# Folding the block inversion of the next chunk into its preparation generator, with new pacing weights for the interleave

A Trainium2 kernel in Tile, reviewed for correctness before it was run.

## The reference

~~~python
import numpy as np
import jax
import jax.numpy as jnp
def _softmax(x, axis=-1):
    return jax.nn.softmax(x, axis=axis)
def _gelu(x):
    return jax.nn.gelu(x, approximate=True)
def _silu(x):
    return jax.nn.silu(x)
def _sigmoid(x):
    return jax.nn.sigmoid(x)
def _layernorm(x, axis=-1, eps=1e-05):
    m = jnp.mean(x, axis=axis, keepdims=True)
    v = jnp.var(x, axis=axis, keepdims=True)
    return (x - m) / jnp.sqrt(v + eps)
def _scatter_add(tgt, idx, src, axis=0):
    return tgt.at[idx].add(src)
def _segment_sum(src, seg, n):
    return jax.ops.segment_sum(src, seg, n)
kernel_name = 'mk_seq_postln_d1_jaxref_r2_3c4de4'
def setup_inputs(seed: int=0):
    np.random.seed(seed)
    _w = jnp.asarray
    def _L0_attn_setup():
        import jax, jax.numpy as jnp
        import numpy as np
        B, S, D_IN, D_H = (8, 1024, 512, 512)
        LR = 0.01
        key = jax.random.key(seed)
        ks = jax.random.split(key, 6)
        return {'in_seq': jax.random.normal(ks[0], (B, S, D_IN), jnp.float32), 'theta_K': jax.random.normal(ks[1], (D_H, D_IN), jnp.float32) * 0.02, 'theta_V': jax.random.normal(ks[2], (D_H, D_IN), jnp.float32) * 0.02, 'theta_Q': jax.random.normal(ks[3], (D_H, D_IN), jnp.float32) * 0.02, 'W0': jax.random.normal(ks[4], (D_H, D_H), jnp.float32) * 0.02, 'b0': jnp.zeros((D_H,), jnp.float32)}
    _L0_attn_in = _L0_attn_setup()
    def _L0_ffn_setup():
        import jax, jax.numpy as jnp
        import numpy as np
        E = 8
        K = 2
        key = jax.random.key(seed)
        ks = jax.random.split(key, 8)
        B, T, d = (4, 1024, 512)
        h = 4 * d // E
        s = 0.02
        X = jax.random.normal(ks[0], (B, T, d), jnp.float32)
        routing_W = jax.random.normal(ks[1], (E, d), jnp.float32) * s
        expert_bias = jnp.zeros((E,), jnp.float32)
        sW1 = jax.random.normal(ks[2], (d, h), jnp.float32) * s
        sb1 = jnp.zeros((h,), jnp.float32)
        sW2 = jax.random.normal(ks[3], (h, d), jnp.float32) * s
        sb2 = jnp.zeros((d,), jnp.float32)
        rW1 = jax.random.normal(ks[4], (E, d, h), jnp.float32) * s
        rb1 = jnp.zeros((E, h), jnp.float32)
        rW2 = jax.random.normal(ks[5], (E, h, d), jnp.float32) * s
        rb2 = jnp.zeros((E, d), jnp.float32)
        return dict(X=X, routing_W=routing_W, expert_bias=expert_bias, sW1=sW1, sb1=sb1, sW2=sW2, sb2=sb2, rW1=rW1, rb1=rb1, rW2=rW2, rb2=rb2)
    _L0_ffn_in = _L0_ffn_setup()
    _d = {'L0_attn_in_seq': _L0_attn_in['in_seq'], 'L0_attn_theta_K': _L0_attn_in['theta_K'], 'L0_attn_theta_V': _L0_attn_in['theta_V'], 'L0_attn_theta_Q': _L0_attn_in['theta_Q'], 'L0_attn_W0': _L0_attn_in['W0'], 'L0_attn_b0': _L0_attn_in['b0'], 'L0_ffn_routing_W': _L0_ffn_in['routing_W'], 'L0_ffn_expert_bias': _L0_ffn_in['expert_bias'], 'L0_ffn_sW1': _L0_ffn_in['sW1'], 'L0_ffn_sb1': _L0_ffn_in['sb1'], 'L0_ffn_sW2': _L0_ffn_in['sW2'], 'L0_ffn_sb2': _L0_ffn_in['sb2'], 'L0_ffn_rW1': _L0_ffn_in['rW1'], 'L0_ffn_rb1': _L0_ffn_in['rb1'], 'L0_ffn_rW2': _L0_ffn_in['rW2'], 'L0_ffn_rb2': _L0_ffn_in['rb2']}
    _x0 = _d['L0_attn_in_seq']
    _d['L0_attn_in_seq'] = jax.random.normal(jax.random.fold_in(jax.random.key(seed), 1), (2, 4096, 512), dtype=_x0.dtype)
    del _x0
    return _d
def reference(L0_attn_in_seq, L0_attn_theta_K, L0_attn_theta_V, L0_attn_theta_Q, L0_attn_W0, L0_attn_b0, L0_ffn_routing_W, L0_ffn_expert_bias, L0_ffn_sW1, L0_ffn_sb1, L0_ffn_sW2, L0_ffn_sb2, L0_ffn_rW1, L0_ffn_rb1, L0_ffn_rW2, L0_ffn_rb2):
    def _L0_attn_ref(in_seq, theta_K, theta_V, theta_Q, W0, b0):
        import jax, jax.numpy as jnp
        import numpy as np
        B, S, D_IN, D_H = (8, 1024, 512, 512)
        LR = 0.01
        d_h = W0.shape[0]
        K = jnp.einsum('bsd,ed->bse', in_seq, theta_K)
        V = jnp.einsum('bsd,ed->bse', in_seq, theta_V)
        Q = jnp.einsum('bsd,ed->bse', in_seq, theta_Q)
        def step(carry, kvq):
            W, b = carry
            k, v, q = kvq
            pred = W @ k + b
            g = 2.0 / d_h * (pred - v)
            W = W - LR * jnp.outer(g, k)
            b = b - LR * g
            out = W @ q + b
            return ((W, b), out)
        def run_seq(k_s, v_s, q_s):
            _, ys = jax.lax.scan(step, (W0, b0), (k_s, v_s, q_s))
            return ys
        return jax.vmap(run_seq)(K, V, Q)
    def _L0_ffn_ref(X, routing_W, expert_bias, sW1, sb1, sW2, sb2, rW1, rb1, rW2, rb2):
        import jax, jax.numpy as jnp
        import numpy as np
        E = 8
        K = 2
        B, T, d = X.shape
        shared = jax.nn.silu(X @ sW1 + sb1) @ sW2 + sb2
        logits = jnp.einsum('btd,ed->bte', X, routing_W) + expert_bias
        activation = jnp.sqrt(jax.nn.softplus(logits))
        top_vals, top_idx = jax.lax.top_k(activation, K)
        combine = jnp.sum(jax.nn.one_hot(top_idx, E, dtype=X.dtype) * top_vals[..., None], axis=-2)
        Xf = X.reshape(-1, d)
        cf = combine.reshape(-1, E)
        hdn = jax.nn.silu(jnp.einsum('nd,edh->enh', Xf, rW1) + rb1[:, None, :])
        y = jnp.einsum('enh,ehd->end', hdn, rW2) + rb2[:, None, :]
        routed = jnp.einsum('ne,end->nd', cf, y).reshape(B, T, d)
        return shared + routed
    x = L0_attn_in_seq
    x = _layernorm(x + _L0_attn_ref(x, L0_attn_theta_K, L0_attn_theta_V, L0_attn_theta_Q, L0_attn_W0, L0_attn_b0), axis=-1)
    x = _layernorm(x + _L0_ffn_ref(x, L0_ffn_routing_W, L0_ffn_expert_bias, L0_ffn_sW1, L0_ffn_sb1, L0_ffn_sW2, L0_ffn_sb2, L0_ffn_rW1, L0_ffn_rb1, L0_ffn_rW2, L0_ffn_rb2), axis=-1)
    return x
_drawn_inputs = setup_inputs
def setup_inputs(seed=0):
    import zlib
    import numpy as np
    out = dict(_drawn_inputs(seed))
    spreads = {'L0_attn_b0': (0.0, 0.1),
     'L0_ffn_expert_bias': (0.0, 0.1),
     'L0_ffn_sb1': (0.0, 0.506),
     'L0_ffn_sb2': (0.0, 0.1),
     'L0_ffn_rb1': (0.0, 0.324),
     'L0_ffn_rb2': (0.0, 0.1)}
    factors = {'L0_attn_theta_K': 3.154, 'L0_attn_theta_V': 3.217}
    for name, (base, spread) in spreads.items():
        noise = np.random.default_rng([zlib.crc32(name.encode()), seed]).standard_normal(out[name].shape)
        drawn = base * np.exp(spread * noise) if base else spread * noise
        out[name] = jnp.asarray(drawn.astype(out[name].dtype))
    for name, factor in factors.items():
        out[name] = (out[name] * factor).astype(out[name].dtype)
    return out
~~~

## The kernel before

This version passed the check below.

~~~python
from contextlib import ExitStack
import concourse.bass as bass
import concourse.tile as tile
from concourse import mybir
from concourse.masks import make_identity
from concourse._compat import with_exitstack
F32 = mybir.dt.float32
BF16 = mybir.dt.bfloat16
I32 = mybir.dt.int32
AF = mybir.ActivationFunctionType
ALU = mybir.AluOpType
AX = mybir.AxisListType
P = 128
LR = 0.01
EPS = 1e-5
SB = 32
HB = SB // 2
NB = P // SB
K = 2
GROUPS = (23, 8)
NW = 3
KQ_PACE, X_PACE, C_PACE = 1.0, 0.5, 5.0
PREP, INVERT = 12.0, 95.0
SKIP = 1 << 20
PSUM = bass.MemoryType.PSUM
def interleave(parts):
    live = [[0.0, total, gen] for total, gen in parts]
    while live:
        part = min(live, key=lambda p: p[0] / p[1])
        try:
            part[0] += next(part[2])
        except StopIteration:
            live.remove(part)
def part_of(gen, amount):
    done = 0.0
    while done < amount:
        try:
            n = next(gen)
        except StopIteration:
            return
        done += n
        yield n
def tile_order(n):
    starts = [0]
    for i in range(NW - 1):
        starts.append(starts[-1] + len(range(i, n, NW)))
    return [starts[k % NW] + k // NW for k in range(n)]
def held(gen, amount):
    yield amount
    yield from gen
@with_exitstack
def postln_block(ctx: ExitStack, tc: tile.TileContext, x, xT, thK, thV, thQ, w0, b0, masks, blk,
                 unit, order, rw, eb, w1s, b1s, w2s, b2s, b2e, wcat, out):
    nc = tc.nc
    B, S, D = x.shape
    NCH = S // P
    DC = D // P
    E = rw.shape[1]
    HF = w1s.shape[1]
    HC = HF // P
    T = B * P
    O2, OB1, OB2 = DC * HF, DC * HF + HC * D, DC * HF + HC * D + HC
    WROW = OB2 + D
    assert sum(GROUPS) == NCH - 1 and wcat.shape[1] == WROW
    BETA = 2.0 * LR / D
    const = ctx.enter_context(tc.tile_pool(name="const", bufs=1))
    xtp = ctx.enter_context(tc.tile_pool(name="xtp", bufs=2))
    xp = ctx.enter_context(tc.tile_pool(name="xp", bufs=3))
    kqp = ctx.enter_context(tc.tile_pool(name="kqp", bufs=2))
    prepp = ctx.enter_context(tc.tile_pool(name="prepp", bufs=2))
    stepp = ctx.enter_context(tc.tile_pool(name="stepp", bufs=2))
    ytp = ctx.enter_context(tc.tile_pool(name="ytp", bufs=1))
    hp = ctx.enter_context(tc.tile_pool(name="hp", bufs=1))
    gp = ctx.enter_context(tc.tile_pool(name="gp", bufs=2))
    cp = ctx.enter_context(tc.tile_pool(name="cp", bufs=2))
    plp = ctx.enter_context(tc.tile_pool(name="plp", bufs=1))
    sm = ctx.enter_context(tc.tile_pool(name="sm", bufs=2))
    invp = ctx.enter_context(tc.tile_pool(name="invp", bufs=1))
    dram = ctx.enter_context(tc.tile_pool(name="dram", bufs=2, space=bass.MemoryType.DRAM))
    ps_p = ctx.enter_context(tc.tile_pool(name="ps_p", bufs=2, space=PSUM))
    ps_s = ctx.enter_context(tc.tile_pool(name="ps_s", bufs=3, space=PSUM))
    ps_f = ctx.enter_context(tc.tile_pool(name="ps_f", bufs=3, space=PSUM))
    xT_t, x_t = {}, {}
    def load_xT(c):
        xT_t[c] = xtp.tile([P, DC, B, P], F32, tag="xT", name=f"xT_{c}")
        nc.sync.dma_start(out=xT_t[c], in_=xT[c])
    def load_x(c):
        x_t[c] = xp.tile([P, B, D], F32, tag="x", name=f"x_{c}")
        nc.sync.dma_start(out=x_t[c],
                          in_=x[:, c * P:(c + 1) * P, :].rearrange("s p d -> p s d"))
    load_xT(0)
    def weight(src, name):
        t = const.tile([P, DC, D], F32, tag=name, name=name)
        nc.sync.dma_start(out=t, in_=src.rearrange("(c p) e -> p c e", p=P))
        return t
    thK_sb = weight(thK, "thK")
    thQ_sb = weight(thQ, "thQ")
    ident = const.tile([P, P], F32, tag="ident", name="ident")
    make_identity(nc, ident)
    ones = const.tile([P, P], F32, tag="ones", name="ones")
    nc.gpsimd.memset(ones, 1.0)
    mask = const.tile([P, 2, P], F32, tag="mask", name="mask")
    nc.sync.dma_start(out=mask, in_=masks)
    blk_sb = const.tile([P, NB], F32, tag="blk", name="blk")
    nc.sync.dma_start(out=blk_sb, in_=blk)
    unit_sb = const.tile([P, 2, SB], F32, tag="unit", name="unit")
    nc.sync.dma_start(out=unit_sb, in_=unit)
    load_xT(1)
    nthV_sb = weight(thV, "thV")
    nc.scalar.mul(nthV_sb, nthV_sb, -1.0)
    W = []
    brep = []
    for s in range(B):
        W.append(weight(w0, f"W{s}"))
        bt = const.tile([P, D], F32, tag=f"brep{s}", name=f"brep{s}")
        nc.sync.dma_start(out=bt, in_=b0.partition_broadcast(P))
        brep.append(bt)
    load_x(0)
    load_x(1)
    rw_sb = const.tile([P, DC, E], F32, tag="rw", name="rw")
    nc.sync.dma_start(out=rw_sb, in_=rw.rearrange("(c p) e -> p c e", p=P))
    eb_sb = const.tile([P, E], F32, tag="eb", name="eb")
    nc.sync.dma_start(out=eb_sb, in_=eb.partition_broadcast(P))
    b1_sb = const.tile([P, HC], F32, tag="b1", name="b1")
    nc.sync.dma_start(out=b1_sb, in_=b1s)
    b2_sb = const.tile([P, D], F32, tag="b2", name="b2")
    nc.sync.dma_start(out=b2_sb, in_=b2s.partition_broadcast(P))
    b1e_sb = const.tile([P, E, HC], F32, tag="b1e", name="b1e")
    nc.sync.dma_start(out=b1e_sb, in_=wcat[:, OB1:OB2].rearrange("(e p) h -> p e h", p=P))
    w1_sb = const.tile([P, DC, HF], F32, tag="w1", name="w1")
    nc.sync.dma_start(out=w1_sb, in_=w1s.rearrange("(c p) h -> p c h", p=P))
    w2_sb = const.tile([P, HC, D], F32, tag="w2", name="w2")
    nc.sync.dma_start(out=w2_sb, in_=w2s.rearrange("(c p) d -> p c d", p=P))
    wbuf = []
    for i in range(NW):
        wbuf.append(const.tile([P, WROW], F32, tag=f"wb{i}", name=f"wb{i}"))
    lower = const.tile([P, E, E], F32, tag="lower", name="lower")
    nc.vector.memset(lower, 0.0)
    for e in range(1, E):
        nc.vector.memset(lower[:, e, 0:e], 1.0)
    def counted(name, n, step, base=0, per_partition=0):
        i = plp.tile([P, n], I32, tag="iota", name=f"i_{name}")
        nc.gpsimd.iota(i, pattern=[[step, n]], base=base, channel_multiplier=per_partition)
        t = const.tile([P, n], F32, tag=name, name=name)
        nc.vector.tensor_copy(t, i)
        return t
    NGM = max(GROUPS)
    NTM = K * B * NGM + E - 1
    row_p = counted("row_p", 1, 0, 0, 1)
    time_p = const.tile([P, len(GROUPS)], F32, tag="time_p", name="time_p")
    nc.sync.dma_start(out=time_p, in_=order[:, 0:P].rearrange("g p -> p g"))
    by_128 = counted("by_128", B * NGM, P)
    code = counted("code", B * NGM, P, 0, 1)
    kk = const.tile([P, K, E], F32, tag="kk", name="kk")
    for k in range(K):
        nc.vector.memset(kk[:, k, :], float(k))
    before = const.tile([P, P], BF16, tag="before", name="before")
    nc.vector.tensor_tensor(before, mask[:, 1, :], ident, ALU.subtract)
    ones16 = const.tile([P, P], BF16, tag="ones16", name="ones16")
    nc.vector.memset(ones16, 1.0)
    class Group:
        def __init__(self, g, c0, n):
            self.g, self.c0, self.n = g, c0, n
            self.rows = n * T
            self.cap = self.rows
            self.tiles = K * self.rows // P + E - 1
            self.order = tile_order(self.tiles)
        def begin(self):
            g = self.g
            def d(tag, shape):
                return dram.tile(shape, F32, tag=f"{tag}{g}", name=f"{tag}{g}", bufs=1)
            self.y, self.base = d("gy", [self.rows, D]), d("gb", [self.rows, D])
            self.tables = [d(f"gt{i}", [E * self.cap, 1]) for i in range(B * K)]
            self.ex = d("ge", [self.tiles * P, D])
            zero = plp.tile([P, E * self.cap // P], F32, tag="big", name=f"zero{g}")
            nc.vector.memset(zero, 0.0)
            for table in self.tables:
                nc.sync.dma_start(out=table.rearrange("(p n) o -> p (n o)", p=P), in_=zero)
            def t(tag, shape, dt=F32):
                return plp.tile(shape, dt, tag=f"{tag}{g}", name=f"{tag}{g}")
            i = plp.tile([P, E], I32, tag="iota", name=f"i_first{g}")
            nc.gpsimd.iota(i, pattern=[[self.cap, E]], base=0, channel_multiplier=0)
            self.first = t("first", [P, E])
            nc.vector.tensor_copy(self.first, i)
            self.next = t("next", [P, E])
            nc.vector.tensor_copy(self.next, self.first)
            self.cw = t("cw", [P, self.n, B, K])
            self.row = t("row", [P, self.n, B, K])
            self.widx = t("widx", [P, self.tiles], I32)
            self.gidx = t("gidx", [P, self.tiles], I32)
            self.sidx = t("sidx", [P, self.n, B, K], I32)
    groups, of_step = [], {}
    for g, n in enumerate(GROUPS):
        groups.append(Group(g, sum(GROUPS[:g]), n))
        for i in range(n):
            of_step[groups[g].c0 + i] = groups[g]
    def layernorm(t, tag, c, s, scalar=False):
        st = sm.tile([P, 6], F32, tag=tag + "st", name=f"{tag}st_{c}_{s}")
        nc.vector.bn_stats(st, t[:, s, :])
        mv = sm.tile([P, 2], F32, tag=tag + "mv", name=f"{tag}mv_{c}_{s}", bufs=3)
        nc.vector.bn_aggr(mv, st)
        rstd = sm.tile([P, 1], F32, tag=tag + "rs", name=f"{tag}rs_{c}_{s}", bufs=3)
        nc.vector.tensor_scalar(rstd, mv[:, 1:2], EPS, None, ALU.add)
        nc.scalar.activation(rstd, rstd, AF.Sqrt)
        yield
        nc.vector.reciprocal(rstd, rstd)
        if scalar:
            shift = sm.tile([P, 1], F32, tag=tag + "sh", name=f"{tag}sh_{c}_{s}")
            nc.vector.tensor_scalar(shift, mv[:, 0:1], rstd, -1.0, ALU.mult, ALU.mult)
            nc.scalar.activation(t[:, s, :], t[:, s, :], AF.Identity, bias=shift, scale=rstd)
        else:
            nc.vector.tensor_scalar(t[:, s, :], t[:, s, :], mv[:, 0:1], rstd,
                                    ALU.subtract, ALU.mult)
        yield
    prepared = {}
    def prep(c):
        xt = xT_t[c]
        KQ = kqp.tile([P, DC, B, 2, P], F32, tag="kq", name=f"kq_{c}")
        for j, th in enumerate((thK_sb, thQ_sb)):
            for ec in range(0, DC, 2):
                ps = ps_p.tile([P, 2, B, P], F32, tag="pp", name=f"pkq_{c}_{j}_{ec}")
                for i in range(2):
                    for dc in range(DC):
                        nc.tensor.matmul(
                            ps[:, i].rearrange("p s t -> p (s t)"),
                            th[:, dc, (ec + i) * P:(ec + i + 1) * P],
                            xt[:, dc].rearrange("p s t -> p (s t)"),
                            start=(dc == 0), stop=(dc == DC - 1))
                    yield KQ_PACE
                for i in range(2):
                    nc.scalar.copy(KQ[:, ec + i, :, j, :], ps[:, i])
        A1 = prepp.tile([P, B, P], F32, tag="A1", name=f"A1_{c}", bufs=1)
        AQ = prepp.tile([P, B, P], F32, tag="AQ", name=f"AQ_{c}")
        for s in range(B):
            ps = ps_p.tile([P, 2, P], F32, tag="pp", name=f"pa_{c}_{s}")
            for ec in range(DC):
                nc.tensor.matmul(ps.rearrange("p j t -> p (j t)"), KQ[:, ec, s, 0, :],
                                 KQ[:, ec, s].rearrange("p j t -> p (j t)"),
                                 start=(ec == 0), stop=(ec == DC - 1))
            nc.vector.tensor_scalar(A1[:, s, :], ps[:, 0, :], 1.0, -BETA, ALU.add, ALU.mult)
            nc.vector.scalar_tensor_tensor(AQ[:, s, :], ps[:, 1, :], 1.0, mask[:, 1, :],
                                           ALU.add, ALU.mult)
            yield KQ_PACE
        dL = dram.tile([NB, B, SB, SB], F32, tag="dL", name=f"dL_{c}")
        for q in range(NB):
            r = slice(q * SB, (q + 1) * SB)
            nc.sync.dma_start(out=dL[q].rearrange("s i j -> i s j"), in_=A1[r, :, r])
        M = A1
        nc.gpsimd.tensor_tensor(M, A1, mask[:, 0:1, :].broadcast_to([P, B, P]), ALU.mult)
        L = invp.tile([P, SB, SB], F32, tag="L", name=f"L_{c}")
        for q in range(NB):
            nc.sync.dma_start(
                out=L[q * SB:(q + 1) * SB].rearrange("p i j -> p (i j)"),
                in_=dL[q].rearrange("s i j -> s (i j)")[None].broadcast_to([HB, B, SB * SB]))
        X = invp.tile([P, 2, SB], F32, tag="X", name=f"X_{c}")
        nc.gpsimd.tensor_copy(X, unit_sb)
        prepared[c] = KQ, AQ, M, L, X
    def invert(c):
        M, L, X = prepared[c][2:]
        for j in range(SB - 1):
            for h in range(2):
                if j >= h * HB:
                    nc.vector.scalar_tensor_tensor(X[:, h, j + 1:], L[:, j + 1:, j],
                                                   X[:, h, j:j + 1], X[:, h, j + 1:],
                                                   ALU.mult, ALU.add)
            if j % 2 == 1 or j >= HB:
                yield X_PACE
        dX = dram.tile([NB, 2, HB * B, SB], F32, tag="dX", name=f"dX_{c}")
        for q in range(NB):
            nc.sync.dma_start(out=dX[q].rearrange("h p i -> p h i"), in_=X[q * SB:(q + 1) * SB])
        CT = invp.tile([P, B, SB], F32, tag="CT", name=f"CT_{c}")
        nc.sync.dma_start(out=CT, in_=dX.rearrange("q h (k s) i -> (q h k) s i", s=B))
        yield C_PACE
        C = invp.tile([P, B, SB], F32, tag="C", name=f"C_{c}")
        nc.vector.transpose(C.rearrange("p s j -> p (s j)"), CT.rearrange("p s j -> p (s j)"))
        DD = []
        for n, t in (("D", C), ("DT", CT)):
            d = prepp.tile([P, B, NB, SB], F32, tag=n, name=f"{n}_{c}", bufs=1)
            nc.vector.tensor_tensor(d, t[:, :, None, :].broadcast_to([P, B, NB, SB]),
                                    blk_sb[:, None, :, None].broadcast_to([P, B, NB, SB]),
                                    ALU.mult)
            DD.append(d.rearrange("p s q j -> p s (q j)"))
        prepared[c] = *prepared[c][:2], M, DD[0], DD[1]
        yield 1.0
    def join(c):
        M, D_, DT = prepared.pop(c)[2:]
        ps = ps_p.tile([P, B, P], F32, tag="pp", name=f"pn_{c}")
        for s in range(B):
            nc.tensor.matmul(ps[:, s, :], M[:, s, :], D_[:, s, :], start=True, stop=True)
        N = prepp.tile([P, B, P], F32, tag="N", name=f"N_{c}", bufs=1)
        nc.scalar.copy(N, ps)
        yield None
        Z = DT
        for l in range(1, NB):
            ps = ps_p.tile([P, B, P], F32, tag="pp", name=f"pz_{c}_{l}")
            for s in range(B):
                nc.tensor.matmul(ps[:, s, :], N[:, s, :], Z[:, s, :], start=True, stop=True)
            Z = prepp.tile([P, B, P], F32, tag="Z", name=f"Z_{c}_{l}", bufs=2)
            nc.vector.tensor_tensor(Z, ps, DT, ALU.add)
            yield Z
    normed = {}
    def step(c):
        KQ, AQ = prepared[c][:2]
        xt, xc = xT_t.pop(c), x_t.pop(c)
        y = xc
        R, F, K, norm = [], [], [], []
        for s in range(B):
            ps = ps_s.tile([P, D], F32, tag="ps", name=f"pr_{c}_{s}")
            for dc in range(DC):
                nc.tensor.matmul(ps, xt[:, dc, s, :], nthV_sb[:, dc, :],
                                 start=(dc == 0), stop=False)
                if dc % 2 == 1:
                    if s > 0:
                        Y = next(levels)
                    yield 2.0
            for ec in range(DC):
                nc.tensor.matmul(ps, KQ[:, ec, s, 0, :], W[s][:, ec, :],
                                 start=False, stop=(ec == DC - 1))
                if ec == 1:
                    if s > 0:
                        Y = next(levels)
                    yield 2.0
            r = stepp.tile([P, D], F32, tag="R", name=f"R_{c}_{s}")
            nc.vector.tensor_tensor(r, ps, brep[s], ALU.add)
            R.append(r)
            nc.gpsimd.tensor_tensor(xc[:, s, :], xc[:, s, :], brep[s], ALU.add)
            if s == 0:
                levels = join(c)
            else:
                Y = next(levels)
            yield 2.5
        for s in range(B):
            ps = ps_s.tile([P, DC, P], F32, tag="ps", name=f"pk_{c}_{s}")
            for ec in range(DC):
                nc.tensor.transpose(ps[:, ec, :], KQ[:, ec, s, 0, :], ident)
            k = stepp.tile([P, DC, P], F32, tag="K", name=f"K_{c}_{s}")
            nc.scalar.copy(k, ps)
            K.append(k)
        yield 2.0
        for s in range(B):
            ps = ps_s.tile([P, D], F32, tag="ps", name=f"pe_{c}_{s}")
            nc.tensor.matmul(ps, Y[:, s, :], R[s], start=True, stop=True)
            f = stepp.tile([P, D], F32, tag="F", name=f"F_{c}_{s}")
            nc.scalar.mul(f, ps, -BETA)
            F.append(f)
            yield 1.0
        for s in range(B):
            ps = ps_s.tile([P, D], F32, tag="ps", name=f"po_{c}_{s}")
            for ec in range(DC):
                nc.tensor.matmul(ps, KQ[:, ec, s, 1, :], W[s][:, ec, :],
                                 start=(ec == 0), stop=False)
                if ec == 1:
                    yield 2.0
            nc.tensor.matmul(ps, AQ[:, s, :], F[s], start=False, stop=True)
            nc.vector.tensor_tensor(y[:, s, :], ps, xc[:, s, :], ALU.add)
            yield 3.0
            for ec in range(DC):
                ps = ps_s.tile([P, D], F32, tag="ps", name=f"pw_{c}_{s}_{ec}")
                nc.tensor.matmul(ps, K[s][:, ec, :], F[s], start=True, stop=True)
                nc.vector.tensor_tensor(W[s][:, ec, :], ps, W[s][:, ec, :], ALU.add)
                yield 1.0
            ps = ps_s.tile([P, D], F32, tag="ps", name=f"pb_{c}_{s}")
            nc.tensor.matmul(ps, ones, F[s], start=True, stop=True)
            nc.vector.tensor_tensor(brep[s], ps, brep[s], ALU.add)
            yield 1.0
            norm.append(layernorm(y, "a", c, s))
            next(norm[s])
            if s == B - 1:
                next(norm[0])
            yield 0.1
        normed[c] = y, norm[B - 1]
    def router(c, yT):
        def small(tag, shape=(P, B, E), bufs=1):
            return sm.tile(list(shape), F32, tag=tag, name=f"{tag}_{c}", bufs=bufs)
        ps = ps_f.tile([P, B, E], F32, tag="pf", name=f"pl_{c}")
        for s in range(B):
            for dc in range(DC):
                nc.tensor.matmul(ps[:, s, :], yT[:, dc, s, :], rw_sb[:, dc, :],
                                 start=(dc == 0), stop=(dc == DC - 1))
        lg = small("lg")
        nc.vector.tensor_tensor(lg, ps, eb_sb[:, None, :].broadcast_to([P, B, E]), ALU.add)
        u = small("u")
        nc.vector.scalar_tensor_tensor(u, lg, -1.0, lg, ALU.mult, ALU.min)
        nc.scalar.activation(u, u, AF.Exp)
        yield
        w = small("w")
        nc.vector.tensor_scalar(w, u, 1.0, None, ALU.add)
        lnw = small("lnw")
        nc.scalar.activation(lnw, w, AF.Ln)
        rank = small("rank")
        full = [P, B, E, E]
        other = lg[:, :, None, :].broadcast_to(full)
        own = lg[:, :, :, None].broadcast_to(full)
        gt = small("gt", full)
        nc.vector.tensor_tensor(gt, other, own, ALU.is_gt)
        eq = small("eq", full)
        nc.vector.tensor_tensor(eq, other, own, ALU.is_equal)
        nc.vector.tensor_tensor(eq, eq, lower[:, None].broadcast_to(full), ALU.mult)
        nc.vector.tensor_tensor(gt, gt, eq, ALU.add)
        nc.vector.tensor_reduce(rank, gt, AX.X, ALU.add)
        yield
        wm = small("wm")
        nc.vector.tensor_scalar(wm, w, -1.0, None, ALU.add)
        z = small("z")
        nc.vector.tensor_scalar(z, wm, 0.0, None, ALU.is_equal)
        nc.vector.tensor_tensor(lnw, lnw, z, ALU.add)
        nc.vector.tensor_tensor(wm, wm, z, ALU.add)
        nc.vector.reciprocal(wm, wm)
        nc.vector.tensor_tensor(lnw, lnw, wm, ALU.mult)
        nc.vector.tensor_tensor(lnw, lnw, u, ALU.mult)
        act = small("act")
        nc.vector.scalar_tensor_tensor(act, lg, 0.0, lnw, ALU.max, ALU.add)
        nc.scalar.activation(act, act, AF.Sqrt)
        if c not in of_step:
            nc.vector.scalar_tensor_tensor(act, rank, K - 0.5, act, ALU.is_lt, ALU.mult)
            yield act
            return
        gr = of_step[c]
        j = c - gr.c0
        chosen = sm.tile([P, B, E], BF16, tag="chosen", name=f"chosen_{c}")
        nc.vector.tensor_scalar(chosen, rank, K - 0.5, None, ALU.is_lt)
        sel = small("sel", (P, B, K, E))
        full = [P, B, K, E]
        nc.vector.tensor_tensor(sel, rank[:, :, None, :].broadcast_to(full),
                                kk[:, None, :, :].broadcast_to(full), ALU.is_equal)
        yield
        ps = ps_f.tile([P, 2, B, E], F32, tag="pf", name=f"pq_{c}")
        for s in range(B):
            nc.tensor.matmul(ps[:, 0, s], before, chosen[:, s], start=True, stop=(s == 0))
            for r in range(s):
                nc.tensor.matmul(ps[:, 0, s], ones16, chosen[:, r], start=False,
                                 stop=(r == s - 1))
        for s in range(B):
            nc.tensor.matmul(ps[:, 1, 0], ones16, chosen[:, s], start=(s == 0),
                             stop=(s == B - 1))
        yield
        place = small("place")
        nc.vector.tensor_tensor(place, ps[:, 0],
                                gr.next[:, None, :].broadcast_to([P, B, E]), ALU.add)
        nc.vector.tensor_tensor(gr.next, ps[:, 1, 0], gr.next, ALU.add)
        for what, to in ((place, gr.row), (act, gr.cw)):
            v = small("selv", (P, B, K, E))
            nc.vector.tensor_tensor(v, sel, what[:, :, None, :].broadcast_to(full), ALU.mult)
            nc.vector.tensor_reduce(to[:, j], v, AX.X, ALU.add)
        ri = sm.tile([P, B, K], I32, tag="ri", name=f"ri_{c}")
        nc.vector.tensor_copy(ri, gr.row[:, j])
        for s in range(B):
            for k in range(K):
                nc.gpsimd.indirect_dma_start(
                    out=gr.tables[s * K + k],
                    out_offset=bass.IndirectOffsetOnAxis(ap=ri[:, s, k:k + 1], axis=0),
                    in_=code[:, j * B + s:j * B + s + 1], in_offset=None,
                    bounds_check=E * gr.cap - 1, oob_is_err=False)
    def shared(c):
        gr = of_step.get(c)
        if gr and c == gr.c0:
            gr.begin()
        y, norm = normed.pop(c)
        next(norm)
        yield 1.5
        yT = ytp.tile([P, DC, B, P], F32, tag="yT", name=f"yT_{c}")
        for dc in range(0, DC, 2):
            ps = ps_f.tile([P, 2, B, P], F32, tag="pf", name=f"pt_{c}_{dc}")
            for s in range(B):
                for i in range(2):
                    nc.tensor.transpose(ps[:, i, s, :], y[:, s, (dc + i) * P:(dc + i + 1) * P],
                                        ident)
            nc.scalar.copy(yT[:, dc:dc + 2].rearrange("p i s t -> p (i s t)"),
                           ps.rearrange("p i s t -> p (i s t)"))
        if gr:
            rows = slice((c - gr.c0) * T, (c - gr.c0 + 1) * T)
            nc.sync.dma_start(out=gr.y[rows].rearrange("(s p) d -> p s d", p=P), in_=y)
        yield 1.0
        routing = router(c, yT)
        next(routing)
        yield 1.5
        for s in range(B):
            nc.gpsimd.tensor_tensor(y[:, s, :], y[:, s, :], b2_sb, ALU.add)
        ps = ps_f.tile([P, HC, T], F32, tag="pf", name=f"ph_{c}")
        h = hp.tile([P, HC, B, P], F32, tag="h", name=f"h_{c}")
        for hc in range(HC):
            cf = next(routing)
            for dc in range(DC):
                nc.tensor.matmul(ps[:, hc, :], w1_sb[:, dc, hc * P:(hc + 1) * P],
                                 yT[:, dc].rearrange("p s t -> p (s t)"),
                                 start=(dc == 0), stop=(dc == DC - 1))
            nc.scalar.activation(h[:, hc].rearrange("p s t -> p (s t)"), ps[:, hc, :],
                                 AF.Silu, bias=b1_sb[:, hc:hc + 1])
            yield 2.0
        next(routing, None)
        yield 0.5
        if not gr:
            ps = ps_f.tile([E, B, P], F32, tag="pf", name=f"pct_{c}")
            for s in range(B):
                nc.tensor.transpose(ps[:, s, :], cf[:, s, :], ident)
            cfT = stepp.tile([E, B, P], F32, tag="K", name=f"cfT_{c}")
            nc.scalar.copy(cfT, ps)
            b2e_sb = stepp.tile([E, D], F32, tag="K", name="b2e")
            nc.sync.dma_start(out=b2e_sb, in_=b2e)
            yield 1.0
        for s in range(B):
            ps = ps_f.tile([P, D], F32, tag="pf", name=f"py_{c}_{s}")
            for hc in range(HC):
                nc.tensor.matmul(ps, h[:, hc, s, :], w2_sb[:, hc, :], start=(hc == 0),
                                 stop=(hc == HC - 1 and gr is not None))
            if not gr:
                nc.tensor.matmul(ps, cfT[:, s, :], b2e_sb, start=False, stop=True)
            nc.vector.tensor_tensor(y[:, s, :], ps, y[:, s, :], ALU.add)
            if s == B - 1:
                next(routing, None)
            yield 2.0
        if not gr:
            last.extend((y, yT, cf))
            return
        nc.sync.dma_start(out=gr.base[rows].rearrange("(s p) d -> p s d", p=P), in_=y)
        if c == gr.c0 + gr.n - 1:
            yield from plan(gr)
    last, dense_w = [], []
    def dense_weights(n):
        for _ in range(n):
            e = len(dense_w)
            if e < 2 + 1 + B:
                t = (thK_sb, thQ_sb, nthV_sb, *W)[e].rearrange("p c d -> p (c d)")
            elif e == E - 1:
                t = wbuf[0][:, 0:OB1]
            else:
                t = kqp.tile([P, DC * D], F32, tag="kq", name=f"wd_{e}")
            nc.sync.dma_start(out=t, in_=wcat[e * P:(e + 1) * P, 0:OB1])
            dense_w.append(t)
    def dense(c):
        y, yT, cf = last
        h_e = {}
        for e in range(E + 1):
            if e < E:
                w = dense_w[e]
                h_e[e] = stepp.tile([P, HC, T], F32, tag="F", name=f"hd_{e}")
                for hc in range(HC):
                    ps = ps_f.tile([P, T], F32, tag="pf", name=f"pd_{e}_{hc}")
                    for dc in range(DC):
                        nc.tensor.matmul(ps, w[:, dc * HF + hc * P:dc * HF + (hc + 1) * P],
                                         yT[:, dc].rearrange("p s t -> p (s t)"),
                                         start=(dc == 0), stop=(dc == DC - 1))
                    nc.scalar.activation(h_e[e][:, hc, :], ps, AF.Silu,
                                         bias=b1e_sb[:, e, hc:hc + 1])
                    yield 2.0
            if e > 0:
                w, h = dense_w[e - 1], h_e.pop(e - 1)
                for s in range(B):
                    ps = ps_s.tile([P, D], F32, tag="ps", name=f"pyd_{e}_{s}")
                    for hc in range(HC):
                        nc.tensor.matmul(ps, h[:, hc, s * P:(s + 1) * P],
                                         w[:, O2 + hc * D:O2 + (hc + 1) * D],
                                         start=(hc == 0), stop=(hc == HC - 1))
                    nc.vector.scalar_tensor_tensor(y[:, s, :], ps, cf[:, s, e - 1:e], y[:, s, :],
                                                   ALU.mult, ALU.add)
                    if e == E:
                        for _ in layernorm(y, "d", c, s, scalar=True):
                            pass
                        nc.sync.dma_start(out=out[s, c * P:(c + 1) * P, :], in_=y[:, s, :])
                    yield 2.0
    def plan(gr):
        NT, CAP, g = gr.tiles, gr.cap, gr.g
        def tmp(tag, shape, name=None, dt=F32):
            return plp.tile(shape, dt, tag=tag, name=f"{name or tag}_{g}")
        by_time = tmp("has", [P, NT], "by_time")
        nc.sync.dma_start(out=by_time, in_=order[g, 0:NT].partition_broadcast(P))
        count = tmp("count", [P, E])
        nc.vector.tensor_tensor(count, gr.next, gr.first, ALU.subtract)
        full = [P, E, CAP // P]
        more = tmp("big", full, "more")
        nc.vector.tensor_tensor(more, by_128[:, None, 0:CAP // P].broadcast_to(full),
                                count[:, :, None].broadcast_to(full), ALU.is_lt)
        tiles = tmp("tiles", [P, E])
        nc.vector.tensor_reduce(tiles, more, AX.X, ALU.add)
        low = tmp("low", [P, E, E])
        nc.vector.tensor_tensor(low, lower, tiles[:, None, :].broadcast_to([P, E, E]), ALU.mult)
        upto = tmp("upto", [P, E])
        nc.vector.tensor_reduce(upto, low, AX.X, ALU.add)
        nc.vector.tensor_tensor(upto, upto, tiles, ALU.add)
        past = tmp("past", [P, E])
        nc.vector.tensor_scalar(past, upto, time_p[:, g:g + 1], None, ALU.is_le)
        r = tmp("r", [P, 2])
        nc.vector.tensor_reduce(r[:, 0:1], past, AX.X, ALU.add)
        nc.vector.tensor_tensor(past, past, tiles, ALU.mult)
        nc.vector.tensor_reduce(r[:, 1:2], past, AX.X, ALU.add)
        nc.vector.scalar_tensor_tensor(r[:, 0:1], r[:, 0:1], float(CAP // P), time_p[:, g:g + 1],
                                       ALU.mult, ALU.add)
        nc.vector.tensor_tensor(r[:, 0:1], r[:, 0:1], r[:, 1:2], ALU.subtract)
        nc.vector.tensor_scalar(r[:, 0:1], r[:, 0:1], float(E * CAP // P - 1), None, ALU.min)
        r32 = tmp("r32", [P, 1], dt=I32)
        nc.vector.tensor_copy(r32, r[:, 0:1])
        yield 0.2
        wr = tmp("wr", [P, NT])
        half = (NT + 1) // 2
        for i in range(0, NT, half):
            r = slice(i, min(i + half, NT))
            full = [P, r.stop - r.start, E]
            over = tmp("big", full, f"over{i}")
            nc.vector.tensor_tensor(over, by_time[:, r, None].broadcast_to(full),
                                    upto[:, None, :].broadcast_to(full), ALU.is_ge)
            nc.vector.tensor_reduce(wr[:, r], over, AX.X, ALU.add)
        nc.vector.tensor_scalar(wr, wr, float(E - 1), float(P), ALU.min, ALU.mult)
        nc.vector.tensor_scalar(wr, wr, row_p, None, ALU.add)
        has = tmp("has", [P, NT - NW])
        nc.vector.tensor_tensor(has, wr[:, NW:], wr[:, :NT - NW], ALU.is_equal)
        nc.vector.tensor_copy(gr.widx[:, 0:NW], wr[:, 0:NW])
        nc.vector.scalar_tensor_tensor(gr.widx[:, NW:], has, float(SKIP), wr[:, NW:],
                                       ALU.mult, ALU.add)
        step = tmp("step", [P, E - 1])
        nc.vector.tensor_scalar(step, tiles[:, 0:E - 1], float(P), float(-CAP),
                                ALU.mult, ALU.add)
        n = gr.n * B * K
        full = [P, n, E - 1]
        rows = gr.row.rearrange("p n s k -> p (n s k)")
        adj = tmp("big", full, "adj")
        nc.vector.tensor_tensor(adj, rows[:, :, None].broadcast_to(full),
                                gr.first[:, None, 1:].broadcast_to(full), ALU.is_ge)
        nc.vector.tensor_tensor(adj, adj, step[:, None, :].broadcast_to(full), ALU.mult)
        sl = tmp("sl", [P, n])
        nc.vector.tensor_reduce(sl, adj, AX.X, ALU.add)
        nc.vector.tensor_tensor(gr.sidx.rearrange("p n s k -> p (n s k)"), sl, rows, ALU.add)
        codes = tmp("big", [NT, B * K, P], "codes")
        for i, table in enumerate(gr.tables):
            nc.gpsimd.indirect_dma_start(
                out=codes[:, i, :], out_offset=None, in_=table.rearrange("(r n) o -> r (n o)", n=P),
                in_offset=bass.IndirectOffsetOnAxis(ap=r32[0:NT, 0:1], axis=0),
                bounds_check=E * CAP // P - 1, oob_is_err=False)
        yield 8.0
        ps = ps_f.tile([P, NT], F32, tag="pf", name=f"pc_{g}")
        for i in range(B * K):
            nc.tensor.matmul(ps, codes[:, i, :], ident[0:NT, 0:NT], start=(i == 0),
                             stop=(i == B * K - 1))
        nc.vector.tensor_copy(gr.gidx, ps)
        yield 0.2
    def routed(gr):
        NT = gr.tiles
        g_t, gT, h_t = {}, {}, {}
        def tokens(k):
            g_t[k] = gp.tile([P, D], F32, tag="g", name=f"g_{gr.g}_{k}", bufs=3)
            nc.gpsimd.indirect_dma_start(
                out=g_t[k], out_offset=None, in_=gr.y,
                in_offset=bass.IndirectOffsetOnAxis(ap=gr.gidx[:, k:k + 1], axis=0),
                bounds_check=gr.rows - 1, oob_is_err=False)
        def weights(k):
            nc.gpsimd.indirect_dma_start(
                out=wbuf[k % NW], out_offset=None, in_=wcat,
                in_offset=bass.IndirectOffsetOnAxis(ap=gr.widx[:, k:k + 1], axis=0),
                bounds_check=E * P - 1, oob_is_err=False)
        def turn(k):
            ps = ps_f.tile([P, DC, P], F32, tag="pf", name=f"pg_{gr.g}_{k}")
            t = g_t.pop(k)
            for dc in range(DC):
                nc.tensor.transpose(ps[:, dc, :], t[:, dc * P:(dc + 1) * P], ident)
            gT[k] = gp.tile([P, DC, P], F32, tag="gT", name=f"gT_{gr.g}_{k}", bufs=1)
            nc.scalar.copy(gT[k], ps)
        def hidden(k):
            w, t = wbuf[k % NW], gT.pop(k)
            ps = ps_f.tile([P, HC, P], F32, tag="pf", name=f"phe_{gr.g}_{k}")
            for hc in range(HC):
                for dc in range(DC):
                    nc.tensor.matmul(ps[:, hc, :], w[:, dc * HF + hc * P:dc * HF + (hc + 1) * P],
                                     t[:, dc, :], start=(dc == 0), stop=(dc == DC - 1))
            h_t[k] = gp.tile([P, HC, P], F32, tag="he", name=f"he_{gr.g}_{k}")
            for hc in range(HC):
                nc.scalar.activation(h_t[k][:, hc, :], ps[:, hc, :], AF.Silu,
                                     bias=w[:, OB1 + hc:OB1 + hc + 1])
        def second(k):
            w, h = wbuf[k % NW], h_t.pop(k)
            ps = ps_f.tile([P, D], F32, tag="pf", name=f"pye_{gr.g}_{k}")
            for hc in range(HC):
                nc.tensor.matmul(ps, h[:, hc, :], w[:, O2 + hc * D:O2 + (hc + 1) * D],
                                 start=(hc == 0), stop=(hc == HC - 1))
            o = gp.tile([P, D], F32, tag="o", name=f"o_{gr.g}_{k}")
            nc.vector.tensor_tensor(o, ps, w[:, OB2:OB2 + D], ALU.add)
            v = gr.order[k]
            nc.sync.dma_start(out=gr.ex[v * P:(v + 1) * P], in_=o)
        for k in range(NW):
            tokens(k)
            weights(k)
        yield 4.5
        turn(0)
        yield 0.5
        for k in range(NT):
            if k + NW < NT:
                tokens(k + NW)
            hidden(k)
            if k + 1 < NT:
                turn(k + 1)
            yield 2.5
            second(k)
            if k + NW < NT:
                weights(k + NW)
            yield 2.0
    def collect(gr):
        got = {}
        def fetch(j):
            c = gr.c0 + j
            acc = cp.tile([P, B, D], F32, tag="acc", name=f"acc_{c}", bufs=3)
            nc.gpsimd.dma_start(out=acc,
                                in_=gr.base[j * T:(j + 1) * T].rearrange("(s p) d -> p s d", p=P))
            z = []
            for s in range(B):
                for k in range(K):
                    t = cp.tile([P, D], F32, tag=f"z{s}{k}", name=f"z_{c}_{s}_{k}")
                    nc.gpsimd.indirect_dma_start(
                        out=t, out_offset=None, in_=gr.ex,
                        in_offset=bass.IndirectOffsetOnAxis(ap=gr.sidx[:, j, s, k:k + 1], axis=0),
                        bounds_check=gr.tiles * P - 1, oob_is_err=False)
                    z.append(t)
            got[j] = acc, z
        fetch(0)
        yield 2.0
        for j in range(gr.n):
            c = gr.c0 + j
            if j + 1 < gr.n:
                fetch(j + 1)
            acc, z = got.pop(j)
            norm = []
            for s in range(B):
                for k in range(K):
                    nc.vector.scalar_tensor_tensor(acc[:, s, :], z[s * K + k],
                                                   gr.cw[:, j, s, k:k + 1], acc[:, s, :],
                                                   ALU.mult, ALU.add)
                    yield 0.8
                norm.append(layernorm(acc, "f", c, s, scalar=True))
                next(norm[s])
                yield 0.4
                if s > 0:
                    next(norm[s - 1])
            next(norm[B - 1])
            nc.scalar.dma_start(out=out[:, c * P:(c + 1) * P, :].rearrange("s p d -> p s d"),
                                in_=acc)
    TILE, COLLECT, SHARED, PLAN, DENSE = 4.5, 4.0, 15.0, 10.0, 64.0
    a, b = groups
    tiles = [routed(gr) for gr in groups]
    collects = [collect(gr) for gr in groups]
    spread = range(b.c0 + 1, NCH - 4)
    COLLECTED = {NCH - 4: 5, NCH - 3: 5, NCH - 2: 5, NCH - 1: 3}
    ahead = prep(1)
    ctx.enter_context(tc.manual_schedule(engines={mybir.EngineType.PE, mybir.EngineType.DVE}))
    interleave([(PREP, prep(0))])
    interleave([(INVERT, invert(0)), (7 * KQ_PACE, part_of(ahead, 7 * KQ_PACE))])
    for c in range(NCH):
        parts = [(43.0, step(c))]
        if c + 1 < NCH:
            parts.append((PREP - 7 * KQ_PACE, ahead) if c == 0 else (PREP, prep(c + 1)))
        if c > 0:
            parts.append((INVERT, invert(c)))
        if c > 0:
            amount = SHARED + (PLAN if c in (b.c0, NCH - 1) else 0.0)
            parts.append((amount * (2 if c == NCH - 1 else 1), shared(c - 1)))
        if c in spread:
            amount = (a.tiles + 3) * TILE / len(spread)
            parts.append((amount, part_of(tiles[0], amount)))
        if c > spread[-1]:
            amount = COLLECTED[c] * COLLECT
            parts.append((1.5 * amount, held(part_of(collects[0], amount), 0.25 * amount)))
        interleave(parts)
        if c + 2 < NCH:
            load_xT(c + 2)
            load_x(c + 2)
        if c == NCH - 2:
            dense_weights(2)
    dense_weights(1 + B + 2)
    next(tiles[1])
    interleave([(b.tiles * TILE, tiles[1]), (60.0, shared(NCH - 1)),
                ((a.n - sum(COLLECTED.values())) * COLLECT, collects[0])])
    dense_weights(E - len(dense_w))
    interleave([(DENSE, dense(NCH - 1)), (b.n * COLLECT, collects[1])])
def _masks(np):
    i, j = np.arange(P)[:, None], np.arange(P)[None, :]
    mask = np.stack([i // SB < j // SB, i <= j], 1)
    blk = i // SB == np.arange(NB)[None, :]
    k = np.arange(P)[:, None, None] % SB // 2
    unit = np.arange(SB)[None, None, :] == np.array([0, HB])[None, :, None] + k
    return mask.astype(np.float32), blk.astype(np.float32), unit.astype(np.float32)
def kernel(**inputs):
    import numpy as np
    import concourse.bacc as bacc
    from concourse.bass_utils import run_bass_kernel_spmd
    a = {k.removeprefix("L0_"): np.asarray(v) for k, v in inputs.items()}
    x = a["attn_in_seq"]
    B, S, D = x.shape
    H = a["ffn_sW1"].shape[1]
    E = a["ffn_rW1"].shape[0]
    def rows(w):
        return w.reshape(E, w.shape[1] // P, P, w.shape[2]).transpose(0, 2, 1, 3).reshape(E, P, -1)
    wcat = np.concatenate(
        [rows(a["ffn_rW1"]), rows(a["ffn_rW2"]),
         a["ffn_rb1"].reshape(E, H // P, P).transpose(0, 2, 1),
         np.broadcast_to(a["ffn_rb2"][:, None, :], (E, P, D))], 2).reshape(E * P, -1)
    mask, blk, unit = _masks(np)
    tiles = [K * n * B + E - 1 for n in GROUPS]
    order = np.array([tile_order(n) + [0] * (max(max(tiles), P) - n) for n in tiles], np.float32)
    arrays = {
        "x": x,
        "xT": x.reshape(B, S // P, P, D // P, P).transpose(1, 4, 3, 0, 2),
        "thK": a["attn_theta_K"].T,
        "thV": a["attn_theta_V"].T,
        "thQ": a["attn_theta_Q"].T,
        "w0": a["attn_W0"].T,
        "b0": a["attn_b0"],
        "masks": mask,
        "blk": blk,
        "unit": unit,
        "order": order,
        "rw": a["ffn_routing_W"].T,
        "eb": a["ffn_expert_bias"],
        "w1": a["ffn_sW1"],
        "b1": a["ffn_sb1"].reshape(H // P, P).T,
        "w2": a["ffn_sW2"],
        "b2": a["ffn_sb2"],
        "b2e": a["ffn_rb2"],
        "wcat": wcat,
    }
    arrays = {f"{k}_in": np.ascontiguousarray(v) for k, v in arrays.items()}
    nc = bacc.Bacc("TRN2", target_bir_lowering=False, num_devices=1)
    args = [nc.dram_tensor(k, v.shape, mybir.dt.from_np(v.dtype), kind="ExternalInput").ap()
            for k, v in arrays.items()]
    out = nc.dram_tensor("y_out", x.shape, F32, kind="ExternalOutput").ap()
    with tile.TileContext(nc) as tc:
        postln_block(tc, *args, out)
    r = run_bass_kernel_spmd(nc, [arrays], core_ids=[0])
    return r.results[0]["y_out"]
~~~

## The change

The kernel walks 32 chunks of a sequential fast-weight update, and each chunk needs the inverse of a triangular matrix built from its keys. The small-block inversion used to run at the start of the chunk that needs it. Here it becomes the tail of `prep(c + 1)`, so it runs during `step(c)` and its DMA round trips and serial vector chain are hidden a whole chunk ahead. `L_PACE` is added, the other pacing constants and `PREP` are retuned, and the warm-up runs `prep(0)` alongside the K/Q projections of chunk 1.

~~~diff
--- before.py
+++ after.py
@@ -18,10 +18,10 @@
 NB = P // SB
 K = 2
 GROUPS = (23, 8)
 NW = 3
-KQ_PACE, X_PACE, C_PACE = 1.0, 0.5, 5.0
-PREP, INVERT = 12.0, 95.0
+KQ_PACE, L_PACE, X_PACE, C_PACE = 5.5, 13.0, 0.9, 7.0
+PREP = 108.0
 SKIP = 1 << 20
 PSUM = bass.MemoryType.PSUM
 def interleave(parts):
     live = [[0.0, total, gen] for total, gen in parts]
@@ -253,11 +253,9 @@
                 out=L[q * SB:(q + 1) * SB].rearrange("p i j -> p (i j)"),
                 in_=dL[q].rearrange("s i j -> s (i j)")[None].broadcast_to([HB, B, SB * SB]))
         X = invp.tile([P, 2, SB], F32, tag="X", name=f"X_{c}")
         nc.gpsimd.tensor_copy(X, unit_sb)
-        prepared[c] = KQ, AQ, M, L, X
-    def invert(c):
-        M, L, X = prepared[c][2:]
+        yield L_PACE
         for j in range(SB - 1):
             for h in range(2):
                 if j >= h * HB:
                     nc.vector.scalar_tensor_tensor(X[:, h, j + 1:], L[:, j + 1:, j],
@@ -279,9 +277,9 @@
             nc.vector.tensor_tensor(d, t[:, :, None, :].broadcast_to([P, B, NB, SB]),
                                     blk_sb[:, None, :, None].broadcast_to([P, B, NB, SB]),
                                     ALU.mult)
             DD.append(d.rearrange("p s q j -> p s (q j)"))
-        prepared[c] = *prepared[c][:2], M, DD[0], DD[1]
+        prepared[c] = KQ, AQ, M, DD[0], DD[1]
         yield 1.0
     def join(c):
         M, D_, DT = prepared.pop(c)[2:]
         ps = ps_p.tile([P, B, P], F32, tag="pp", name=f"pn_{c}")
@@ -737,16 +735,13 @@
     spread = range(b.c0 + 1, NCH - 4)
     COLLECTED = {NCH - 4: 5, NCH - 3: 5, NCH - 2: 5, NCH - 1: 3}
     ahead = prep(1)
     ctx.enter_context(tc.manual_schedule(engines={mybir.EngineType.PE, mybir.EngineType.DVE}))
-    interleave([(PREP, prep(0))])
-    interleave([(INVERT, invert(0)), (7 * KQ_PACE, part_of(ahead, 7 * KQ_PACE))])
+    interleave([(PREP, prep(0)), (PREP, part_of(ahead, 8 * KQ_PACE))])
     for c in range(NCH):
         parts = [(43.0, step(c))]
         if c + 1 < NCH:
-            parts.append((PREP - 7 * KQ_PACE, ahead) if c == 0 else (PREP, prep(c + 1)))
-        if c > 0:
-            parts.append((INVERT, invert(c)))
+            parts.append((PREP - 8 * KQ_PACE + 30.0, held(ahead, 30.0)) if c == 0 else (PREP, prep(c + 1)))
         if c > 0:
             amount = SHARED + (PLAN if c in (b.c0, NCH - 1) else 0.0)
             parts.append((amount * (2 if c == NCH - 1 else 1), shared(c - 1)))
         if c in spread:
~~~

## The check

The check is the build for the chip, then a run in the instruction-level simulator with its race detector on. The run must end, and the outputs must be finite and agree with the reference within bounds. The ways it can end:

A. it passes
B. a data race: two accesses to the same memory (SBUF, PSUM or DRAM) that nothing orders, a PSUM bank conflict among them
C. a semaphore race: a wait that different increments can meet, or an increment or clear that is not ordered with a wait and can change what the wait sees
D. deadlock or hang: instructions wait on each other for ever, whether the build finds the cycle, the simulator stops, or the run times out
E. NaN or inf turns up in an output or on the way
F. wrong values: finite, but they differ from the reference by more than the check allows
G. a read of memory that was never written or still holds another tile's data, or an access out of bounds
H. the build refuses the kernel: no space, an operand or instruction that the hardware rules do not allow, or a check of the builder such as low-precision accumulation
I. the chip stops the program with an error

## The review, before the run

The arithmetic is untouched. What moves is the order in which PE and DVE, both under `manual_schedule`, meet the preparation work. The main risk is a single-buffered tile whose new version is written before the last reader of the old one in that order. A missing name or a stale tuple is the second risk.

**Weights.** `prep` now yields 8×5.5 = 44 for K/Q, 2×5.5 = 11 for A1/AQ, and 13 for L. It then yields 23×0.9 = 20.7 for the X columns, 7 for CT and 1, which is 96.7 of 108. `step` is given a total of 43. Its `join` levels are drawn on the way to 10.5 (`pn`, the only reader of M and D), 12.5, 14.5 and 17.0 (the last reader of DT).

**A1/M (`bufs=1`).** `A1_{c+1}` is first written on the ninth `next`, when prep stands at 44/108 = 0.407. `interleave` picks the least fraction, so step is then at least at 17.5/43. `pn` was issued by 10.5, and all of join by 17.0 (0.395). This is safe, and it is the closest margin in the steady state.

**D and DT (`bufs=1`).** They are written at 95.7/108 = 0.886, long after join. Safe.

**L, X, CT, C (`bufs=1`).** All readers of version c lie inside `prep(c)`, which is drained before trip c begins. Safe.

**AQ, KQ, dL, dX (two buffers).** Version c+1 of AQ and KQ replaces c−1, whose readers ended in the previous trip; the readers of dL and dX lie inside their own `prep`.

**Warm-up.** `part_of(ahead, 8 * KQ_PACE)` stops exactly at 44.0, since 5.5×8 is exact. Chunk 1 therefore halts before its A1 write and cannot displace `A1_0`. It does keep its last `pkq` PSUM tile, because the two `nc.scalar.copy` calls follow the eighth yield.

**`ps_p` (two slots of one bank).** While both preparations run, each holds one slot, and each traces its copies before it allocates again. After `ahead` pauses, `prep(0)` runs `pa_0_0` and `pa_0_1` through the other slot; each is consumed before the next yield. In trip 0, `pn_0`, `pz_0_1` and `pz_0_2` also pass one at a time through that slot. No more than two tiles are live, so no slot cycle forms. Total banks stay 2+3+3 = 8.

**Trip 0.** `held(ahead, 30.0)` puts `ahead` at 30/94 = 0.319, so it resumes when step reaches 14.5 (0.337). `pn_0` has been issued, so `A1_1` may take the slot. The last `pz_0_3` follows, and needs only N, Z and DT. `D_1` is written near 81.7/94 = 0.869, after join. Calling `next` inside `part_of` does not close `ahead`, and `yield from` resumes it.

**Names.** `INVERT` and `invert` have no uses left. `prepared[c] = KQ, AQ, M, DD[0], DD[1]` matches `prepared[c][:2]` in `step` and `[2:]` in `join`. The merged locals (`C`, `X`, `h`, `j`, `d`, `n`, `t`) shadow nothing `prep` needs later. Chunk c's entry exists before `step(c)`, because each interleave drains its parts.

**Reuse of weights as dense storage.** `dense_weights(2)` overwrites thK and thQ after trip NCH−2, by which time `prep(NCH-1)` has finished.

**Other generators.** `step`, `shared`, `routed` and `collect` keep their own totals, so their order against each other does not move. With preparation they share the engines, and `step` also shares `pp`, `xT` and the tiles that `prep` hands over (`KQ`, `AQ`, `M`, `D`, `DT`).

**DMA round trips.** DVE now waits in order for L and CT inside trip c. Those chains depend only on earlier DVE, GpSimd and DMA work, so this can stall but cannot close a cycle. The DRAM dependencies are the same tracked tiles as before.

**Numerics, shapes and capacity.** Operands, accumulation order, tags and tile sizes are unchanged, as are the writes that initialise X and L.

Least trust goes to the trip-0 handover, where a paused generator holds one `pp` slot while `join(0)` uses the other. The count closes.

Chances: A 94%, B 1%, C 0.5%, D 2.5%, E 0.3%, F 0.7%, G 0.4%, H 0.5%, I 0.1%.
Forecast: A.

## The result

The version passed the check.

## An earlier try

An earlier version of this change deadlocked:

~~~text
DeadlockException: Deadlock detected!
Tile i_first1_9275 (needed by I-9276, InstIota from kernel.py::182) is waiting for a slot of tag 'iota' of pool 'plp' (bufs=1); all of that tag's slots are held by i_first0_608.
Tile xT_2_582 (needed by I-583, InstDMACopy from kernel.py::86) is waiting for a slot of tag 'xT' of pool 'xtp' (bufs=2); all of that tag's slots are held by xT_0_105, xT_1_124.
Tile x_3_981 (needed by I-982, InstDMACopy from kernel.py::89) is waiting for a slot of tag 'x' of pool 'xp' (bufs=3); all of that tag's slots are held by x_0_137, x_1_139, x_2_584.
Tile X_2_823 (needed by I-824, InstTensorCopy from kernel.py::256) is waiting for a slot of tag 'X' of pool 'invp' (bufs=1); all of that tag's slots are held by X_1_407.
Tile pn_0_412 (needed by I-413, InstMatmult from kernel.py::287) is waiting for a slot of tag 'pp' of pool 'ps_p' (bufs=2); all of that tag's slots are held by pa_1_0_373, pa_1_1_382.
Tile A1_1_371 (needed by I-378, InstTensorScalarPtr from kernel.py::240) is waiting for a slot of tag 'A1' of pool 'prepp' (bufs=1); all of that tag's slots are held by A1_0_278.
[cut]
~~~

From that version to this one:

~~~diff
--- before.py
+++ after.py
@@ -740,7 +740,7 @@
     for c in range(NCH):
         parts = [(43.0, step(c))]
         if c + 1 < NCH:
-            parts.append((PREP - 8 * KQ_PACE, ahead) if c == 0 else (PREP, prep(c + 1)))
+            parts.append((PREP - 8 * KQ_PACE + 30.0, held(ahead, 30.0)) if c == 0 else (PREP, prep(c + 1)))
         if c > 0:
             amount = SHARED + (PLAN if c in (b.c0, NCH - 1) else 0.0)
             parts.append((amount * (2 if c == NCH - 1 else 1), shared(c - 1)))
~~~

## Which parts matter

Each of these was run through the same check:

- the change without its part at lines 257 to 259 (from `prepared[c] = KQ, AQ, M, L, X`) of the kernel before: was refused by the build ("AssertionError: matmul output free dimension mismatch: expected 32 (rhs free dimension), but got 128 /   line 755, in postln_block: interleave(parts) /   line 31, in interleave: part[0] += next(part[2])")

## Why

**What decides.** The earlier try and this version differ by one line in trip 0. With `(PREP - 8 * KQ_PACE, ahead)` the build found a deadlock. With `held(ahead, 30.0)` and 30.0 added to the total, the check passed.

**The cycle in the earlier try.** The warm-up leaves `ahead` after its eighth yield, so its next call writes `pa_1_0` and `A1_1`.
- With a total of 64, its first two calls are made at 0 and 5.5/64 = 0.086.
- Its third call comes at 11/64 = 0.172, and it then stands at 24/64 = 0.375.
- `step(0)` issues `pn_0` when it leaves 8.5/43 = 0.198.

Code order was therefore `pa_1_0`, the write of `A1_1`, `pa_1_1`, and only later `pn_0`. The instruction numbers agree: I-378 stands before I-413.

`A1_1` waits for the single slot held by `A1_0`. `A1_0` is also `M`, and its last reader is the later `pn_0`. `pn_0` waits for a `pp` slot. Both are held by the earlier `pa_1_0` and `pa_1_1`, which are freed only by the instructions that write `A1_1` and `AQ_1`. That closes the ring.

`X_2` waiting on `X_1` fits as a consequence. The `X_1` chain stands behind the `A1_1` write in the DVE order fixed by `manual_schedule`. The other printed waits look like consequences too, but the list is cut.

**Why the hold breaks it.** `held` yields 30.0 before touching `ahead`, which puts it at 30/94 = 0.319. Step passes 10.5 (`pn_0`), 12.5 (`pz_0_1`) and 14.5 (`pz_0_2`) before `ahead` moves. `pn_0` now precedes both `pa_1_0` and the `A1_1` write, so the waiter on `A1_0` stands after its last reader.

In code order `ahead` holds one `pp` slot until then, because the copies of its last K/Q tile follow the eighth yield. Join's tiles pass one at a time through the other slot.

**Steady state.** `prep(c + 1)` reaches its A1 write at 44/108 = 0.407. Step leaves 14.5 at 0.337, which issues the last level, and stands at 17.0/43 = 0.395, so the whole join precedes the write. A `KQ_PACE` cut far enough to bring both `pa` tiles ahead of `pn` would rebuild the same ring (not run).

**D, DT, L, X, CT, C.** `D` and `DT` are rewritten at 95.7/108 = 0.886, after join. The others are read only inside `prep`, and each interleave drains its parts before the next trip.

**The tuple.** `join` unpacks `prepared.pop(c)[2:]` as M, D and DT. With the part at lines 257 to 259 left out, the build refused a matmul: "expected 32 (rhs free dimension), but got 128". That fits `invert` being defined but never called, so that `join` took L, whose row `L[:, s, :]` has 32 columns, as D. The new `prepared[c] = KQ, AQ, M, DD[0], DD[1]` works only because it is now reached inside `prep`.

**Not settled.** No run shows the smallest hold that works. By count, a hold above about 15.8 puts `pn_0` before `pa_1_0`; about 9 would still put it before `pa_1_1`, leaving it a slot (not run). No run varied `KQ_PACE` or `PREP` alone, nor tried a third `pp` buffer. Whether the change is faster is not shown.

## On a chip

Nothing shown ran on a chip, and a pass does not measure what the retuned pacing constants gain or lose in time. The Trainium skill's SBUF page says that a VectorE instruction with two SBUF inputs contends with a GpSimd instruction that reads SBUF, and that the later one blocks fully. The X chain reads L and X from SBUF beside GpSimd adds, so its real cost on the chip is open.

## The review in hindsight

The forecast was right. The deciding step was the trip-0 count: "`held(ahead, 30.0)` puts `ahead` at 30/94 = 0.319, so it resumes when step reaches 14.5 (0.337). `pn_0` has been issued, so `A1_1` may take the slot." The earlier try failed at exactly this place, and its failure came from that one line.

The review also saw that the paused generator keeps a `pp` slot because its two copies follow the eighth yield. It named the trip-0 handover as the least trusted place. The steady-state figure of 0.407 against 0.395 is correct and covers the same hazard in later trips.

One thing is incomplete rather than wrong. `A1` and `ps_p` were closed as separate items, while the deadlock ran through both at once: `A1_1` behind `pn_0`, and `pn_0` behind the two `pa` tiles. Computing the order without the hold would have shown what the 30.0 protects and how much of it is slack.

## What to carry to other kernels

When work is moved between generators whose order is set by pacing weights, recompute the first trip separately, because a generator that was partly run beforehand starts from another fraction. For each single-buffered tile, check that the last reader of the old version stands in code before the first writer of the new one. Then look for rings through two pools: a PSUM tile with a reader that writes the waiting tile holds its slot for as long as that wait lasts. When a producer is merged into another generator, check that the tuple it publishes still matches what the consumer unpacks.
